# A change to a kernel

A Trainium2 kernel in raw Bass. Each change is traced through the code before it is run; then its result is given, and at the end why.

## The inputs

From the reference program:

~~~python
kernel_name = 'mk_sandwich_d4_jaxref_r8_18dee2'
~~~

The reference program's inputs, by name, type and shape:

~~~text
L0_attn_x: float32 [8, 256, 128]
L0_attn_qkv_w: float32 [128, 384]
L0_attn_qkv_b: float32 [384]
L0_attn_out_w: float32 [128, 128]
L0_attn_out_b: float32 [128]
L0_ffn_sg: float32 [352, 128]
L0_ffn_su: float32 [352, 128]
L0_ffn_sd: float32 [128, 352]
L0_ffn_rg: float32 [7, 352, 128]
L0_ffn_ru: float32 [7, 352, 128]
L0_ffn_rd: float32 [7, 128, 352]
L0_ffn_wr: float32 [7, 128]
L0_ffn_rb: float32 [7]
L1_attn_w_qkv: float32 [128, 384]
L1_attn_w_out: float32 [128, 128]
L1_attn_b_out: float32 [128]
L1_ffn_Wp1: float32 [128, 128]
L1_ffn_bp1: float32 [128]
L1_ffn_Wp2: float32 [128, 8]
L1_ffn_bp2: float32 [8]
L1_ffn_W1: float32 [8, 128, 256]
L1_ffn_b1: float32 [8, 256]
L1_ffn_W2: float32 [8, 256, 128]
L1_ffn_b2: float32 [8, 128]
L1_ffn_Wo: float32 [128, 128]
L1_ffn_bo: float32 [128]
L2_attn_Wq: float32 [128, 1024]
L2_attn_Wk: float32 [128, 256]
L2_attn_Wv: float32 [128, 256]
L2_attn_Wpost: float32 [1024, 128]
L2_ffn_Wp1: float32 [128, 128]
L2_ffn_bp1: float32 [128]
L2_ffn_Wp2: float32 [128, 8]
L2_ffn_bp2: float32 [8]
L2_ffn_W1: float32 [8, 128, 256]
L2_ffn_b1: float32 [8, 256]
L2_ffn_W2: float32 [8, 256, 128]
L2_ffn_b2: float32 [8, 128]
L2_ffn_Wo: float32 [128, 128]
L2_ffn_bo: float32 [128]
L3_attn_Wq: float32 [128, 128]
L3_attn_Wk: float32 [128, 128]
L3_attn_Wv: float32 [128, 128]
L3_attn_Wo: float32 [128, 128]
L3_ffn_centroid: float32 [8, 128]
L3_ffn_Wg: float32 [8, 128, 342]
L3_ffn_bg: float32 [8, 342]
L3_ffn_W1: float32 [8, 128, 342]
L3_ffn_b1: float32 [8, 342]
L3_ffn_W2: float32 [8, 342, 128]
L3_ffn_b2: float32 [8, 128]
~~~

## The kernel

This version passes the check below. Parts that the changes do not touch are left out, as marked.

~~~python
from contextlib import ExitStack
import numpy as np
import concourse.bass as bass
from concourse import mybir
F32 = mybir.dt.float32
F32R = mybir.dt.float32r
U32 = mybir.dt.uint32
I32 = mybir.dt.int32
BF16 = mybir.dt.bfloat16
ALU = mybir.AluOpType
ACT = mybir.ActivationFunctionType
AX = mybir.AxisListType.X
P = 128
SEQS = 8
SEQ = 256
T = SEQ // P
TILES = SEQS * T
NH = 16
NG = 4
# ... lines 20 to 25 left out
ROWS = 24
NE = 8
F_EXP = {0: 352, 3: 342}
FC = 3
RT = 4
RUN = RT * P
# ... lines 32 to 35 left out
        self.sem, self.per = sem, per
    def credit(self, eng):
        eng.sem_inc(self.sem, DEPTH * self.per)
    def at(self, i, c, back=0):
# ... lines 40 to 45 left out
        self.sem, self.sig, self.per, self.n = sem, Signal(sem, per), per, 0
# ... lines 47 to 95 left out
class Stage:
# ... lines 97 to 101 left out
        self.ps = ctx.enter_context(nc.psum_tensor(f"{name}_banks", [P, 8, BANK], F32))
    def sb(self, name, shape, dt=F32):
        return self.ctx.enter_context(self.nc.sbuf_tensor(f"{self.name}_{name}", shape, dt))
    def sem(self, name):
        self.sems.append(self.nc.alloc_semaphore(name=f"{self.name}_{name}"))
        return self.sems[-1]
# ... lines 108 to 145 left out
        last = norm.apply(nc, j, f[:, j, :], f[:, j, :])
# ... lines 147 to 149 left out
        last = nc.vector.tensor_tensor(x[:, tile0 + j, :], x[:, tile0 + j, :], f[:, j, :], ALU.add)
# ... lines 151 to 153 left out
        self.sem, self.n = sem, 0
# ... lines 155 to 159 left out
def attention8(nc, g, layer, key, prefetch=None, background=None, spare=None):
    causal, rope = layer == 0, layer == 1
    HS = 3 if causal else 4
    S = 2 * HS
# ... lines 164 to 169 left out
    with ExitStack() as ctx:
        st = Stage(nc, ctx, f"a{layer}")
        ps = st.ps
        at = columns(g.w[key], ATT8[layer])
# ... lines 174 to 179 left out
        yT = st.sb("yT", [P, SEQ])
# ... lines 181 to 198 left out
        loaded = g.loaded[key]
# ... lines 200 to 213 left out
        valid = range(SEQS)
        SLOTS = SEQS + 5
# ... lines 216 to 219 left out
        def half(k):
# ... lines 221 to 251 left out
        def _(pool):
# ... lines 253 to 262 left out
            def low(e, part):
                (_, gu_lo, down), (gu, full, rest) = weight_parts(spare, layer, e), raw_parts(spare, layer, e)
                gu_hi, r = weight_parts(spare, layer, e)[0], F_EXP[layer] - 2 * P
                if part < 2:
                    pool.wait_ge(gu_high, e + 1)
                    cols = slice(part * F_EXP[layer], (part + 1) * F_EXP[layer])
# ... lines 269 to 275 left out
            def step(s, u):
                i0, ip, i4 = s, s - 1, s - 5
                if causal and s - 3 in valid:
                    mask(s - 3, u)
                if spare and 0 <= s - 4 < NE and u in LOW:
                    low(s - 4, LOW[u])
                if u == 0 and i4 in valid:
                    pool.wait_ge(out_var, i4 + 1)
                    nc.gpsimd.tensor_tensor(rstd["out"][:, i4, :], var["out"][:, i4, :], g.minus_half[:, 0:T],
                                            ALU.pow).then_inc(out_rstd, 1)
                if u == (1 if causal else DI) and i0 in valid:
                    pool.wait_ge(in_var, i0 + 1)
                    nc.gpsimd.tensor_tensor(rstd["in"][:, i0, :], var["in"][:, i0, :], g.minus_half[:, 0:T],
                                            ALU.pow).then_inc(in_rstd, 1)
                if u == 2 and i0 < 4:
                    nc.gpsimd.memset(V[i0][:, :, :, DV:COLS], 0.0)
                    nc.gpsimd.memset(V[i0][:, :, :, D8:DV], 1.0).then_inc(constants, 1)
                if u == 2 and ip in valid and rope and ip >= 1:
                    pool.wait_ge(rot_ready, ip + 1)
                    pool.wait_ge(lo_ready, 2 * ip)
                    for k in range(2):
                        nc.gpsimd.tensor_tensor(qk[:, half(k)], qk[:, half(k)], rot[:, half(k)], ALU.add).then_inc(qk_ready, 1)
                if u == (3 if causal else 4) and ip in valid and ip >= 1:
                    pool.wait_ge(stack_ps, 4 * ip)
                    for k in range(2):
                        pool.wait_ge(hi_ready, 2 * ip + k + 1)
                        nc.gpsimd.tensor_tensor(lo[:, half(k)], qk[:, half(k)], hi[:, half(k)].bitcast(F32),
                                                ALU.subtract).then_inc(lo_ready, 1)
                if u == PX and i4 in valid:
                    pool.wait_ge(fn_ready, i4 + 1)
                    nc.gpsimd.tensor_tensor(x[:, T * i4:T * i4 + T, :], x[:, T * i4:T * i4 + T, :], f[i4 % 2][:, :, :],
                                            ALU.add).then_inc(x_done, 1)
# ... lines 308 to 314 left out
        def _(dve):
# ... lines 316 to 355 left out
            def step(s, u):
# ... lines 357 to 441 left out
        def _(act):
# ... lines 443 to 459 left out
            def stacked(i, n):
# ... lines 461 to 464 left out
                bank = ps[:, bank_stack(i, n), :].rearrange("p (g t) -> p g t", g=2)
# ... lines 466 to 490 left out
            def step(s, u):
                ip, i1, i2, i3 = s - 1, s - 2, s - 3, s - 4
                before = (s, u - 1) if u else (s - 1, S - 1)
                i, h, units = values_at(*before)
                if i in valid and units and units[-1] % 2 == 1:
                    to_sbuf(i, h, units[-1] // 2)
                if u == 1 and i3 == LASTS:
                    to_sbuf_last()
                if i2 in valid:
                    exps(i2, u)
                if u == 0 and ip in valid:
                    act.wait_ge(yT_ps, ip + 1)
                    if ip >= 1:
                        act.wait_ge(v_ps, ip)
                        act.wait_ge(rot_ps if rope else qk_ps, ip)
                    nc.scalar.activation(yT[:, :], ps[:, 0, 0:SEQ], ACT.Copy).then_inc(yT_ready, 1)
                if u == 0 and i2 in valid:
                    row(i2, 1)
                if u == MV and ip in valid and rope:
                    act.wait_ge(v_ps, ip + 1)
                    if ip < 4:
                        act.wait_ge(constants, ip + 1)
                    if ip >= 4:
                        act.wait_ge(pv_done, 4 * (ip - 3))
                    nc.scalar.activation(V[ip % 4][:, :, :, 0:D8],
                                         ps[:, 0, 0:SEQ].rearrange("p (t h d) -> p t h d", t=T, h=NH),
                                         ACT.Copy).then_inc(v_ready, 1)
                if u == (2 if causal or ip == 0 else 3) and ip in valid:
                    high(ip, 0)
                if u == (2 if ip == 0 else AK) and ip in valid:
                    high(ip, 1)
                if u == HS and i1 in valid:
                    row(i1, 0)
                if spare and u == 1 and 0 <= s - 4 < NE:
                    high_parts(s - 4)
                if ip in valid:
                    for n in stacks(u):
                        stacked(ip, n)
                if u == MO and i3 in valid:
                    act.wait_ge(cxT_ps, i3 + 1)
                    if i3 >= 1:
                        act.wait_ge(out_ps, i3)
                    nc.scalar.activation(cxT[:, :], ps[:, 7, 0:SEQ], ACT.Copy).then_inc(cxT_ready, 1)
# ... lines 534 to 537 left out
        def _(pe):
# ... lines 539 to 545 left out
            def scores(i1, i2, u):
# ... lines 547 to 565 left out
                for b in range(4):
                    if i2 in valid:
                        q, kk = QT[i2 % 3], KT[i2 % 3]
                        kt, gp = k // 2, k % 2
                        for x_ in range(2):
                            j = 2 * pair(i2, h) + x_
                            rows = slice(32 * j, 32 * j + ROWS + 1)
# ... lines 573 to 580 left out
                    if i1 in valid:
                        q, kk = QT[i1 % 3], KT[i1 % 3]
                        t, gp = (1, k - 1) if causal else (k // 2, k % 2)
                        for x_ in range(2):
                            j = 2 * pair(i1, h) + x_
                            rows = slice(32 * j, 32 * j + ROWS)
# ... lines 587 to 620 left out
            def values_last(kt):
                done = (HS - 1 if causal else 2) if kt == 0 else HS
# ... lines 623 to 658 left out
            def step(s, u):
# ... lines 660 to 680 left out
                if u == 1 and ip in valid:
# ... lines 682 to 692 left out
                    last.then_inc(v_ps, 1)
# ... lines 694 to 703 left out
                if ip in valid:
                    if 0 in stacks(u) and s == (3 if causal else 2):
                        busy(4, 7)
                    for n in stacks(u):
# ... lines 708 to 714 left out
                        if n == 1:
                            pe.wait_ge(v_ready, ip + 1)
                            if i1 in valid:
                                pe.wait_ge(mrow_ready, 2 * i1 + 1)
# ... lines 719 to 742 left out
            for s in range(SLOTS):
                for u in range(S):
# ... lines 745 to 752 left out
                    elif n and s == SEQS + 1:
                        pe.wait_ge(mrow_ready, 2 * (s - 3) + 2)
# ... lines 755 to 758 left out
def load_experts(eng, layer, src_gu, src_down, w, plane=None):
    n = ROUTED[layer]
    last_rows = ROWS_DOWN[layer] - (FC - 1) * P
    if n < NE:
        eng.dma_start(w["raw_gu"][:, :], src_gu[n, :, :]).then_inc(w["loaded"], 16)
        for c in range(FC):
            r = P if c < FC - 1 else last_rows
            eng.dma_start(w["raw_down"][0:r, c, :], src_down[n, c * P:c * P + r, :]).then_inc(w["loaded"], 16)
    eng.dma_start(w["gu_lo"][:, :, :].bitcast(F32), src_gu[0:n, :, :].rearrange("e p f -> p e f")).then_inc(w["loaded"], 16)
    if plane is not None:
        eng.dma_start(w["last_row"][:, :, :], plane.rearrange("p (e f) -> p e f", e=n)).then_inc(w["loaded"], 16)
    for c in range(FC):
        r = P if c < FC - 1 else last_rows
        eng.dma_start(w["down"][0:r, :, c, 1, :].bitcast(F32),
                      src_down[0:n, c * P:c * P + r, :].rearrange("e p d -> p e d")).then_inc(w["loaded"], 16)
def expert_weights(nc, ctx, layer):
    n, width = ROUTED[layer], 2 * F_EXP[layer]
    def sb(name, shape, dt=F32R):
        return ctx.enter_context(nc.sbuf_tensor(f"e{layer}_{name}", shape, dt))
# ... lines 778 to 784 left out
    w["loaded"] = ctx.enter_context(nc.semaphore(f"e{layer}_loaded"))
# ... lines 786 to 805 left out
ROW = P + 2
# ... lines 807 to 812 left out
def fill_rows(eng, g, layer, part, parts, done):
    n = dispatch_rows(layer) // P
    a, b = n * part // parts, n * (part + 1) // parts
    eng.dma_start(g.rows[layer][a:b, :, :].rearrange("n p c -> p n c"),
                  g.fill[:, :].rearrange("p (o c) -> p o c", o=1).to_broadcast([P, b - a, ROW])).then_inc(done, 16)
# ... lines 818 to 827 left out
def mixed_events(W):
# ... lines 829 to 837 left out
    for k in range(RUNS + 3):
        a, b, c, d = k, k - 1, k - 2, k - 3
        step = [("c_shift", c), ("c_res", c), ("c_scores", b), ("c_proj", a), ("stats", c), ("send", d - 1, 3),
# ... lines 841 to 851 left out
    at = events.index(("spot", RUNS - 1)) + 1
    events = events[:at] + [("slot", -2), ("slot", -1), ("gap", RUNS - 1)] + events[at:]
    return events + [("map", 0)] + [("slot", s) for s in range(W + 2)]
def experts(nc, g, layer, key, w, mix=None, out=None):
# ... lines 856 to 866 left out
    rows, acc = g.rows[layer], g.acc[layer]
    with ExitStack() as ctx:
        st = Stage(nc, ctx, f"m{layer}")
        ps = st.ps
        at = columns(g.w[key], MOE[layer])
        yrow = [st.sb(f"yrow{k}", [P, TILES, ROW]) for k in range(2)]
        yT = [st.sb(f"yT{k}", [P, RUN]) for k in range(2)]
# ... lines 874 to 892 left out
        before = st.sb("before", [P, NE, NE])
        upto = st.sb("upto", [P, NE, NE])
        last_of, taken, done, step, past = (st.sb(n, [P, NE]) for n in ("last_of", "taken", "done", "step", "past"))
# ... lines 896 to 931 left out
        loaded = g.loaded[key]
# ... lines 933 to 972 left out
        bank = 4 if by_distance else 7
# ... lines 974 to 997 left out
        def _(sp):
# ... lines 999 to 1001 left out
            for b in range(NB):
# ... lines 1003 to 1009 left out
                sp.dma_start(yb[b % YB][:, :], rows[n, :, :]).then_inc(block_loaded[b % YB], 16)
# ... lines 1011 to 1018 left out
        def _(pool):
# ... lines 1020 to 1028 left out
            def power(k, r, ready, done):
                pool.wait_ge(ready, r + 1)
                nc.gpsimd.tensor_tensor(rstd[k][:, tiles(r)], var[k][:, tiles(r)], g.minus_half[:, 0:RT],
                                        ALU.pow).then_inc(done, 1)
# ... lines 1033 to 1080 left out
        def _(dve):
            dve.wait_ge(loaded, 16)
# ... lines 1083 to 1105 left out
            def moments(k, r, src, done):
# ... lines 1107 to 1115 left out
                nc.vector.tensor_scalar(var[k][:, tiles(r)], mv[k][:, tiles(r), 1], EPS, None, ALU.add).then_inc(done, 1)
# ... lines 1117 to 1119 left out
            def less_last(e):
                dve.wait_ge(w["loaded"], w["parts"])
                raw_gu, _, _ = raw_parts(w, layer, e)
                nc.vector.tensor_tensor(raw_gu, raw_gu, w["last_row"][:, e, :], ALU.subtract).then_inc(less_ready, 1)
            def split(e):
# ... lines 1125 to 1130 left out
                nc.vector.tensor_tensor(down[0:r, 2, 1, :], raw_rest, down[0:r, 2, 0, :].bitcast(F32),
                                        ALU.subtract).then_inc(split_ready, 1)
# ... lines 1133 to 1157 left out
            def shifts(k, r, o, ready, done):
                dve.wait_ge(ready, r + 1)
                nc.vector.scalar_tensor_tensor(o[:, tiles(r)], mv[k][:, tiles(r), 0], -1.0, rstd[k][:, tiles(r)],
                                               ALU.mult, ALU.mult).then_inc(done, 1)
# ... lines 1162 to 1202 left out
            def gaps(r):
# ... lines 1204 to 1210 left out
                nc.vector.tensor_tensor(gap[k][:, :], best[:, :, 1], best[:, :, 0], ALU.subtract).then_inc(gap_ready, 1)
# ... lines 1212 to 1291 left out
            def low_y(i):
# ... lines 1293 to 1295 left out
                nc.vector.tensor_tensor(y_lo[i % 3][:, :], ps[:, 4, 0:P], y_hi[i % 3][:, :].bitcast(F32),
                                        ALU.subtract).then_inc(y_lo_ready, 1)
# ... lines 1298 to 1308 left out
            def low_hT(i):
# ... lines 1310 to 1312 left out
                nc.vector.tensor_tensor(hT_lo[i % 2][:, :, :], ps[:, 5, 0:FC * P].rearrange("p (c t) -> p c t", c=FC),
                                        hT_hi[i % 2][:, :, :].bitcast(F32), ALU.subtract).then_inc(hT_lo_ready, 1)
# ... lines 1315 to 1407 left out
        def _(act):
            nc.scalar.preload_act_table(ACT.Exp if by_distance else ACT.Silu)
            def high(e):
                r = down_rows_of[2]
                act.wait_ge(w["loaded"], w["parts"])
# ... lines 1413 to 1417 left out
                nc.scalar.activation(down[0:r, 2, 0, :], raw_rest, ACT.Copy).then_inc(hi_ready, 1)
            def normed(r, ready, done, o, src, k, by):
# ... lines 1420 to 1423 left out
                last.then_inc(done, 1)
            def high_y(i):
# ... lines 1426 to 1428 left out
                nc.scalar.activation(y_hi[i % 3][:, :], ps[:, 4, 0:P], ACT.Copy).then_inc(y_hi_ready, 1)
# ... lines 1430 to 1434 left out
            def high_hT(i):
# ... lines 1436 to 1438 left out
                nc.scalar.activation(hT_hi[i % 2][:, :, :], ps[:, 5, 0:FC * P].rearrange("p (c t) -> p c t", c=FC),
                                     ACT.Copy).then_inc(hT_hi_ready, 1)
            def results(i):
# ... lines 1442 to 1444 left out
                if kind == "shared":
                    nc.scalar.activation(shared[:, b, :], o, ACT.Copy).then_inc(second_ready, 1)
                elif by_distance:
                    if i >= 2:
                        act.wait_ge(result_ready, i - 1)
                    nc.scalar.activation(second[i % 2][:, :], o, ACT.Copy, scale=yb[b % YB][:, P + 1:P + 2]).then_inc(
                        second_ready, 1)
                else:
                    if b >= RB:
                        act.wait_ge(result_sent[b % RB], 16 * (b // RB))
                    nc.scalar.activation(result[b % RB][:, :], o, ACT.Copy).then_inc(second_ready, 1)
            for kind, r, *_ in events:
                if kind == "c_norm":
# ... lines 1458 to 1460 left out
                    nc.scalar.activation(cyT[:, :], ps[:, 0, :], ACT.Copy).then_inc(c_yT_ready, 1)
                if kind == "c_proj":
                    act.wait_ge(c_qk_ps, r + 1)
                    nc.scalar.activation(cqk[r % 2][:, :, :].rearrange("p (b t) c -> p b (t c)", b=2), ps[:, 2:4, :],
                                         ACT.Copy).then_inc(c_qk_ready, 1)
# ... lines 1466 to 1468 left out
                    nc.scalar.activation(cvT[r % 2][:, :], ps[:, 1, :], ACT.Copy).then_inc(c_v_ready, 1)
# ... lines 1470 to 1477 left out
                if kind == "c_zn":
# ... lines 1479 to 1481 left out
                    nc.scalar.activation(ccT[:, :], ps[:, 5, :], ACT.Copy).then_inc(c_cx_ready, 1)
# ... lines 1483 to 1487 left out
                if kind == "norm":
# ... lines 1489 to 1491 left out
                    nc.scalar.activation(yT[r % 2][:, :], ps[:, 7, :], ACT.Copy).then_inc(yT_ready, 1)
                    act.wait_ge(y_ready, r + 1)
                    n = P - 1 if by_distance else P
                    nc.scalar.activation(yrow[1][:, tiles(r), 0:n], yrow[0][:, tiles(r), 0:n], ACT.Copy).then_inc(copied, 1)
# ... lines 1496 to 1521 left out
        def _(pe):
            mm = nc.tensor.matmul
            pe.wait_ge(loaded, 16)
            if by_distance:
                pe.wait_ge(g.loaded[mix], 16)
# ... lines 1527 to 1537 left out
            def channel_projections(r):
# ... lines 1539 to 1547 left out
                mm(ps[:, 1, :], cat["wv"], cyT[:, :], start=True, stop=True).then_inc(c_v_ps, 1)
# ... lines 1549 to 1579 left out
            def ranks(r):
# ... lines 1581 to 1584 left out
                if not by_distance and r + 1 < RUNS:
                    pe.wait_ge(yT_ready, r + 2)
# ... lines 1587 to 1657 left out
            for kind, r, *_ in events:
# ... lines 1659 to 1673 left out
                if kind == "norm":
                    if r >= 1:
                        pe.wait_ge(yT_ready, r)
# ... lines 1677 to 1686 left out
                if kind == "router":
                    pe.wait_ge(yT_ready, r + 1)
# ... lines 1689 to 1729 left out
    at, off = {}, 0
    for name, width in names:
        at[name] = tensor[:, off:off + width]
# ... lines 1733 to 1735 left out
def selected_ffn(nc, g, layer, key, experts_dram, load_next=None):
    x = g.x
    with ExitStack() as ctx:
        st = Stage(nc, ctx, f"f{layer}")
        ps = st.ps
        wb = g.w[key]
        at = columns(wb, SEL)
# ... lines 1743 to 1751 left out
        yT = [st.sb(f"yT{k}", [P, SEQ]) for k in range(SEQS)]
# ... lines 1753 to 1761 left out
        loaded = g.loaded[key]
# ... lines 1763 to 1823 left out
        def _(dve):
            dve.wait_ge(loaded, 16)
            nc.vector.tensor_scalar(bo[:, :], at["bo"], 0.3, None, ALU.mult).then_inc(bo_ready, 1)
            def moments(k, of, src, done):
# ... lines 1828 to 1839 left out
                nc.vector.tensor_scalar(var[k][:, some, :], mv[k][:, some, :, 1], EPS, None, ALU.add).then_inc(done, 1)
            def in_moments(k):
                moments("in", [2 * k, 2 * k + 1], lambda i, j: x[:, i * T + j, :], in_var)
            def normed(i):
                dve.wait_ge(in_rstd, i // 2 + 1)
                for j in range(T):
                    last = nc.vector.tensor_scalar(y[i][:, j, :], x[:, i * T + j, :], mv["in"][:, i, j, 0:1],
                                                   rstd["in"][:, i, j:j + 1], ALU.subtract, ALU.mult)
# ... lines 1848 to 1858 left out
            nc.vector.tensor_scalar(y_last[:, :], x_last[:, :], last_mv[:, 0:1], last_rstd[:, 0:1], ALU.subtract,
# ... lines 1860 to 1876 left out
            for s in range(1, SEQS + 2):
# ... lines 1878 to 1885 left out
                if s - 2 in ahead:
# ... lines 1887 to 1890 left out
                    for j in range(T):
                        last = nc.vector.tensor_scalar(t[i % 2][:, j, :], f[i % 3][:, j, :], mv["out"][:, i, j, 0:1],
                                                       rstd["out"][:, i, j:j + 1], ALU.subtract, ALU.mult)
                    last.then_inc(t_ready, 1)
        @block.scalar
        def _(act):
            nc.scalar.preload_act_table(ACT.Gelu)
            act.wait_ge(loaded, 16)
            def to_sbuf(i):
                act.wait_ge(yT_ps, i + 1)
                nc.scalar.activation(yT[i][:, :], ps[:, i % 2, 0:SEQ], ACT.Copy).then_inc(yT_ready, 1)
# ... lines 1902 to 1911 left out
            nc.scalar.activation(y_lastT[:, :], ps[:, 6, 0:SEQS], ACT.Copy).then_inc(y_lastT_ready, 1)
# ... lines 1913 to 1929 left out
        def _(pe):
            mm = nc.tensor.matmul
            pe.wait_ge(loaded, 16)
            def turned(i):
                pe.wait_ge(y_ready, i + 1)
                if i >= 2:
                    pe.wait_ge(yT_ready, i - 1)
# ... lines 1937 to 1955 left out
            def first(i):
                pe.wait_ge(expert_loaded[i], 16)
                pe.wait_ge(yT_ready, i + 1)
                for c in range(2):
                    last = mm(ps[:, 2 + i % 2, c * SEQ:(c + 1) * SEQ], ex[i]["w1"][:, c * P:(c + 1) * P], yT[i][:, :],
# ... lines 1961 to 1987 left out
GQA = [("wq", NH * D64), ("wk", NG * P), ("wv", NG * D64), ("wpost", NH * D64)]
def grouped_attention(nc, g, key, head_rows_dram):
# ... lines 1990 to 1992 left out
    S = PAIRS
    x = g.x
    with ExitStack() as ctx:
        st = Stage(nc, ctx, "a2")
        ps = st.ps
# ... lines 1998 to 2004 stand in the diff
        sum_cols = st.sb("sum_cols", [P, NG, COLS])
        rowmax = [st.sb(f"rowmax{k}", [P, T, NG, 2, 2]) for k in range(2)]
        mrow = [st.sb(f"mrow{k}", [HG, SEQ], F32R) for k in range(2)]
        maxima = st.sb("maxima", [P, NG, 2, SEQ], F32R)
# ... lines 2009 to 2011 left out
        both = [st.sb(f"both{k}", [P, 2, SEQ]) for k in range(4)]
# ... lines 2013 to 2021 left out
        loaded, constants, maxima_clear = g.loaded[key], st.sem("constants_ready"), st.sem("maxima_clear")
        (in_var, in_rstd, y_ready, yT_ps, yT_ready, q_ps, q_hi, q_lo, k_ps, k_hi, k_lo, v_ps, v_ready) = (
            st.sem(n) for n in ("in_var", "in_rstd", "y_ready", "yT_ps", "yT_ready", "q_ps", "q_hi", "q_lo", "k_ps", "k_hi",
                                "k_lo", "v_ps", "v_ready"))
        (score_ps, rowmax_ready, max_ps, mrow_ready, sT_ps, exp_done, pv_ps, craw_ready, sums_ps, recip_ready, recip_out, factor_ready,
         cx_ready, out_ps, f_ready, out_var, out_rstd, fn_ready, x_done) = (st.sem(n) for n in (
# ... lines 2028 to 2033 stand in the diff
        SLOTS = SEQS + 5
        LAST = SEQS - 1
        def bank_q(i, n):
            return (2, 3, 4, 5)[n] if i == 0 else (0, 1, 1, 0)[n]
        def bank_k(i, n):
            return (6, 7)[n] if i == 0 else 1
# ... lines 2040 to 2042 left out
        def halves(bank):
            return ps[:, bank, :].rearrange("p (h t) -> p h t", h=2)
        @block.sync
        def _(sp):
            def place(i, j):
                sp.wait_ge(mrow_ready, NG * i + j + 1)
# ... lines 2049 to 2067 left out
            for s in range(SLOTS):
                if s - 3 in valid:
                    place(s - 3, NG - 1)
                if s - 4 in valid and s - 4 != LAST:
                    spread(s - 4)
                if s - 2 in valid:
                    for j in range(NG - 1):
# ... lines 2075 to 2080 stand in the diff
                pool.wait_ge(exp_done, n + 1)
                if n >= 4:
                    pool.wait_ge(sums_ps, (n - 4) // 2 + 1)
                p = probs[u % 4]
                nc.gpsimd.tensor_tensor(both[u % 4][:, :, :], p[:, :, 0, :], p[:, :, 1, :], ALU.add).then_inc(both_ready, 1)
            def step(s, u):
                i0, i4 = s, s - 5
                if s - 3 in valid:
                    key_halves(s - 3, u)
                if u == 1 and i0 in valid:
                    pool.wait_ge(in_var, i0 + 1)
                    nc.gpsimd.tensor_tensor(rstd["in"][:, i0, :], var["in"][:, i0, :], g.minus_half[:, 0:T],
                                            ALU.pow).then_inc(in_rstd, 1)
                if u == 2 and i4 in valid:
                    pool.wait_ge(out_var, i4 + 1)
                    nc.gpsimd.tensor_tensor(rstd["out"][:, i4, :], var["out"][:, i4, :], g.minus_half[:, 0:T],
                                            ALU.pow).then_inc(out_rstd, 1)
                if u == 4 and i4 in valid:
# ... lines 2099 to 2105 stand in the diff
        @block.vector
        def _(dve):
            def moments(k, i, src, done):
                for j in range(T):
# ... lines 2110 to 2117 left out
                nc.vector.tensor_scalar(var[k][:, i, :], mv[k][:, i, :, 1], EPS, None, ALU.add).then_inc(done, 1)
# ... lines 2119 to 2128 left out
            def low_q(i, n):
# ... lines 2130 to 2133 left out
                nc.vector.tensor_tensor(Q["lo"][i % 3][:, 2 * n:2 * n + 2, :], halves(bank_q(i, n)), o,
                                        ALU.subtract).then_inc(q_lo, 1)
            def low_k(i, n):
                dve.wait_ge(k_hi, 2 * i + n + 1)
                o = K["hi"][i % 3][:, 2 * n:2 * n + 2, :].bitcast(F32)
                nc.vector.tensor_tensor(K["lo"][i % 3][:, 2 * n:2 * n + 2, :], halves(bank_k(i, n)), o,
                                        ALU.subtract).then_inc(k_lo, 1)
# ... lines 2141 to 2151 left out
                nc.vector.tensor_tensor(c, c, halves(2 + n), ALU.mult).then_inc(cx_ready, 1)
            def reciprocals(i):
                dve.wait_ge(sums_ps, NG * i + NG)
                if i >= 1:
# ... lines 2156 to 2162 stand in the diff
                if u == 0 and i3 == LAST:
                    reciprocals(i3)
                if u == 1 and i4 in valid:
                    dve.wait_ge(out_ps, i4 + 1)
                    if i4 >= 2:
                        dve.wait_ge(x_done, i4 - 1)
                    o = ps[:, 0:T, 0:P] if i4 == LAST else ps[:, 1, 0:SEQ].rearrange("p (t d) -> p t d", t=T)
                    nc.vector.tensor_tensor(f[i4 % 2][:, :, :], o, y[i4 % 6][:, :, :], ALU.add).then_inc(f_ready, 1)
                    dve.wait_ge(f_ready, i4 + 1)
                    moments("out", i4, lambda j: f[i4 % 2][:, j, :], out_var)
                if u == 2 and i3 == LAST:
                    for n in range(NG):
                        normalised_last(n)
                if u == 2 and ip in valid:
                    low_q(ip, 0)
                    low_q(ip, 1)
                if u == 3 and ip in valid:
                    low_q(ip, 2)
                if u == 4 and ip in valid:
                    low_q(ip, 3)
# ... lines 2183 to 2185 left out
                if u == 6 and ip in valid and ip >= 2:
                    dve.wait_ge(v_ps, ip + 1)
# ... lines 2188 to 2195 left out
            def step(s, u):
                i0, i1, i3, i4 = s, s - 2, s - 4, s - 5
                finished(s, u)
                if i1 in valid:
                    dve.wait_ge(score_ps, S * i1 + u + 1)
                    if u == 0 and i1 >= 2:
                        dve.wait_ge(max_ps, NG * (i1 - 1))
                    j, n, b = u // 2, u % 2, bank_max(i1, u)
                    nc.vector.reduce_max(rowmax[i1 % 2][:, :, j, :, n].rearrange("p t h -> p h t"),
                                         ps[:, b:b + 2, :].rearrange("p h (t k) -> p h t k", t=T), AX).then_inc(rowmax_ready, 1)
                if u == 0 and i0 in valid:
                    moments("in", i0, lambda j: x[:, i0 * T + j, :], in_var)
                    if i0 == 0:
                        constant_columns()
                if u == 1 and i3 in valid and i3 != LAST:
                    reciprocals(i3)
                if u == 2 and i0 in valid:
                    dve.wait_ge(in_rstd, i0 + 1)
                    if i0 >= 6:
                        dve.wait_ge(f_ready, i0 - 5)
                    for j in range(T):
                        last = nc.vector.tensor_scalar(y[i0 % 6][:, j, :], x[:, i0 * T + j, :], mv["in"][:, i0, j, 0:1],
                                                       rstd["in"][:, i0, j:j + 1], ALU.subtract, ALU.mult)
                    last.then_inc(y_ready, 1)
                if u == 3 and i4 in valid:
                    dve.wait_ge(out_rstd, i4 + 1)
                    for j in range(T):
                        last = nc.vector.tensor_scalar(f[i4 % 2][:, j, :], f[i4 % 2][:, j, :], mv["out"][:, i4, j, 0:1],
                                                       rstd["out"][:, i4, j:j + 1], ALU.subtract, ALU.mult)
                    last.then_inc(fn_ready, 1)
            for s in range(SLOTS):
                for u in range(S):
                    step(s, u)
# ... lines 2229 to 2234 stand in the diff
                    act.wait_ge(sT_ps, S * (i - 2))
                nc.scalar.activation(Q["hi"][i % 3][:, 2 * n:2 * n + 2, :], halves(bank_q(i, n)), ACT.Copy).then_inc(q_hi, 1)
            def high_k(i, n):
                act.wait_ge(k_ps, 2 * i + n + 1)
                nc.scalar.activation(K["hi"][i % 3][:, 2 * n:2 * n + 2, :], halves(bank_k(i, n)), ACT.Copy).then_inc(k_hi, 1)
            def row(i, j):
# ... lines 2241 to 2245 left out
                nc.scalar.activation(mrow[j % 2][:, :], ps[0:HG, 0, 0:SEQ], ACT.Copy, scale=-1.0).then_inc(mrow_ready, 1)
            def finished(s, u):
                ip, i1, i2 = s - 1, s - 2, s - 3
                if u == 1 and ip in valid:
                    act.wait_ge(yT_ps, ip + 1)
                    if i2 in valid:
# ... lines 2252 to 2258 stand in the diff
                    row(i1, (u - 3) // 2)
                if ip in valid:
                    if u == 2:
                        high_q(ip, 0)
# ... lines 2263 to 2270 left out
                    if u == 6 and ip < 2:
                        act.wait_ge(v_ps, ip + 1)
                        nc.scalar.activation(V[ip][:, :, :, :], ps[:, 0, :].rearrange("p (t g d) -> p t g d", t=T, g=NG),
                                             ACT.Copy).then_inc(v_ready, 1)
            def to_sbuf(i, u):
# ... lines 2276 to 2278 left out
                nc.scalar.activation(craw[i % 2][:, u, :], ps[:, 6, 0:SEQ], ACT.Copy).then_inc(craw_ready, 1)
            def step(s, u):
                i2 = s - 3
                finished(s, u)
                if i2 in valid:
                    act.wait_ge(sT_ps, S * i2 + u + 1)
                    if u >= 4 or i2 >= 1:
                        n = S * i2 + u - 4
                        act.wait_ge(sums_ps, n // 2 + 1)
                        act.wait_ge(pv_ps, n + 1)
                    nc.scalar.activation(probs[u % 4][:, :, :, :].rearrange("p h t q -> p h (t q)"), ps[:, 4:6, :], ACT.Exp,
                                         scale=SCALE).then_inc(exp_done, 1)
                i, v = (i2, u - 1) if u else (i2 - 1, S - 1)
                if i in valid:
                    to_sbuf(i, v)
            for s in range(SLOTS):
                for u in range(S):
                    step(s, u)
        @block.tensor
        def _(pe):
            mm = nc.tensor.matmul
            pe.wait_ge(loaded, 16)
            def busy(n, bank):
                for _ in range(n):
                    mm(ps[:, bank, 0:P], g.ident[:, :], g.ident[:, :], start=True, stop=True)
            busy(10, 1)
            def maxima_scores(i, u):
# ... lines 2306 to 2314 left out
                for t in range(T):
                    for h in range(2):
                        rows = slice(D64 * h, D64 * h + D64)
                        last = mm(ps[:, b + h, t * SEQ:(t + 1) * SEQ], Q["hi"][p][rows, u, t * P:(t + 1) * P],
                                  K["hi"][p][rows, j, :], start=True, stop=True)
                last.then_inc(score_ps, 1)
            def scores(i, u):
# ... lines 2322 to 2329 left out
                for h in range(2):
                    r = slice(D64 * h, D64 * h + D64)
                    mm(halves(4 + h), ones_row[r, :], maxima[r, j, n:n + 1, :].to_broadcast([D64, T, SEQ]),
                       start=True, stop=False)
                for kt in range(T):
                    keys = slice(kt * P, (kt + 1) * P)
                    for k_part, q_part in (("hi", "hi"), ("hi", "lo"), ("lo", "hi")):
                        for h in range(2):
                            rows = slice(D64 * h, D64 * h + D64)
                            last = mm(ps[:, 4 + h, kt * SEQ:(kt + 1) * SEQ], K[k_part][p][rows, j, keys],
                                      Q[q_part][p][rows, u, :], start=False, stop=k_part == "lo" and kt == T - 1)
# ... lines 2341 to 2363 left out
                last.then_inc(sums_ps, 1)
            def row_maxima(i, j):
                pe.wait_ge(rowmax_ready, S * i + 2 * j + 2)
                for t in range(T):
# ... lines 2368 to 2385 stand in the diff
                pe.wait_ge(rowmax_ready, S * SEQS)
                pe.wait_ge(exp_done, S * SEQS)
                for j in range(NG):
                    for n in range(2):
# ... lines 2390 to 2392 left out
            def post_last():
                pe.wait_ge(mrow_ready, NG * SEQS)
# ... lines 2395 to 2409 left out
            def step(s, u):
# ... lines 2411 to 2420 left out
                if u == 0:
                    if i2 in valid:
                        pe.wait_ge(mrow_ready, NG * i2 + 3)
# ... lines 2424 to 2439 left out
                if u == 1 and ip in valid:
                    pe.wait_ge(yT_ready, ip + 1)
                    if i2 in valid:
                        pe.wait_ge(mrow_ready, NG * i2 + 4)
# ... lines 2444 to 2449 left out
                if u in (2, 4, 6) and i1 in valid:
                    if NG * i1 + u // 2 - 1:
                        pe.wait_ge(mrow_ready, NG * i1 + u // 2 - 1)
# ... lines 2453 to 2463 left out
                if u == 3 and ip in valid:
                    if ip >= 1:
                        pe.wait_ge(q_lo, NG * ip + 3)
                    if i1 in valid:
                        pe.wait_ge(mrow_ready, NG * i1 + 1)
# ... lines 2469 to 2473 left out
                    project_k(ip, 1)
                if u == 5:
                    if ip in valid:
                        if ip >= 1:
# ... lines 2478 to 2487 stand in the diff
                for u in range(S):
                    step(s, u)
ATT8 = {
    0: [("wqk", 2 * P), ("wv", P), ("wo", P), ("vb", P), ("ob", P), ("qkb", 2)],
    1: [("wqk", 2 * P), ("wrot", 2 * P), ("wv", P), ("wo", P), ("ob", P), ("cos", 2 * SEQ), ("sin", 2 * SEQ)],
# ... lines 2493 to 2495 left out
def program(nc, a, out_dram):
    g = Globals()
    with ExitStack() as ctx:
        def sb(name, shape, dt=F32):
            return ctx.enter_context(nc.sbuf_tensor(name, shape, dt))
# ... lines 2501 to 2506 left out
        g.rows = {k: nc.dram_tensor(f"rows{k}", [dispatch_rows(k) // P, P, ROW], F32).ap() for k in (0, 3)}
        g.acc = {k: nc.dram_tensor(f"acc{k}", [2, TOKENS, P], F32).ap() for k in (0, 3)}
# ... lines 2509 to 2512 left out
        g.w = {"ffn1": sb("w_ffn1", a["ffn1"].shape)}
        before_ffn1 = ctx.enter_context(ExitStack())
        def sb_early(name):
            return before_ffn1.enter_context(nc.sbuf_tensor(name, a[name.removeprefix("w_")].shape, F32))
        g.spread, g.masks, g.pick = sb_early("spread"), sb_early("masks"), sb_early("pick")
        g.w |= {k: sb_early(f"w_{k}") for k in early[:-1]}
        g.loaded = {k: ctx.enter_context(nc.semaphore(f"loaded_{k}")) for k in early + late + ("shared", "first")}
# ... lines 2520 to 2522 left out
        def load_small(sp, names):
            for k in names:
                sp.dma_start(g.w[k][:, :], a[k]).then_inc(g.loaded[k], 16)
        def load_x(sp, k):
            tiles = slice(2 * T * k, 2 * T * k + 2 * T)
# ... lines 2528 to 2541 left out
        def load_rest(sp):
            sp.dma_start(g.ident[:, :], a["ident"]).then_inc(g.loaded["first"], 16)
            sp.dma_start(g.ones_rows[:, :], a["ones_rows"]).then_inc(g.loaded["first"], 16)
            sp.dma_start(g.w["att0"][:, :], a["att0"]).then_inc(g.loaded["att0"], 16)
            load_x(sp, 1)
            sp.dma_start(g.spread[:, :, :], a["spread"]).then_inc(g.loaded["shared"], 16)
            sp.dma_start(g.masks[:, 0:1, :], a["masks"][:, 0:1, :]).then_inc(g.loaded["shared"], 16)
            sp.dma_start(g.pick[:, :], a["pick"]).then_inc(g.loaded["shared"], 16)
# ... lines 2550 to 2560 left out
        g.w |= {k: sb(f"w_{k}", a[k].shape) for k in late}
# ... lines 2562 to 2568 left out
def packed(inputs):
    f32 = lambda k: np.asarray(inputs[k], np.float32)
    rows = lambda v: np.broadcast_to(v, (P, v.shape[-1]))
    cols = lambda v: v.reshape(-1, P).T
# ... lines 2573 to 2599 left out
    a["att0"] = np.hstack([f32("L0_attn_qkv_w"), f32("L0_attn_out_w"), rows(f32("L0_attn_qkv_b")[2 * P:]),
                           rows(f32("L0_attn_out_b")), cols(f32("L0_attn_qkv_b")[:2 * P])])
# ... lines 2602 to 2608 left out
    a["att1"] = np.hstack([qkv1[:, :2 * P], turned, qkv1[:, 2 * P:], f32("L1_attn_w_out"), rows(f32("L1_attn_b_out")),
                           cos, sin])
    for k in (1, 2):
        c = lambda n: f32(f"L{k}_ffn_{n}")
        a[f"ffn{k}"] = np.hstack([c("Wp1"), cols(c("bp1")), c("Wp2"), rows(c("bp2")), c("Wo"), rows(c("bo"))])
# ... lines 2614 to 2616 left out
    wk = f32("L2_attn_Wk").reshape(P, NG, 1, D64)
    post = f32("L2_attn_Wpost").reshape(NH // 2, P, P).transpose(1, 0, 2).reshape(P, NH * D64)
    a["att2"] = np.hstack([f32("L2_attn_Wq"), np.broadcast_to(wk, (P, NG, 2, D64)).reshape(P, NG * P),
# ... lines 2620 to 2623 left out
    iota = rows(np.arange(NE, dtype=np.float32))
    t = lambda k: f32(k).T
    pad = lambda v, n: np.pad(v, [(0, n - v.shape[0])] + [(0, 0)] * (v.ndim - 1))
# ... lines 2627 to 2631 left out
    a["moe0"] = np.hstack([pad(f32("L0_ffn_wr"), NE).T, rows(logit_bias), iota])
# ... lines 2633 to 2639 left out
def kernel(**inputs):
# ... lines 2641 to 2644 left out
    shape = (SEQS, SEQ, P)
# ... lines 2646 to 2650 left out
~~~

## The check

Each version is built for the chip and then run in the instruction-level simulator with its race detector on. The run must end, and the outputs must be finite and agree with the reference within bounds. A version can fail by a data race, a semaphore race, a deadlock, NaN or inf, wrong values, a read of memory that it has not written, or a refusal by the build. The simulator fills memory that was never written with NaN and refuses most reads of bytes that still belong to an earlier tile.

## Change 1, to the kernel above

~~~diff
--- before.py
+++ after.py
@@ -1998,7 +1998,10 @@
         at = columns(g.w[key], GQA)
         y = [st.sb(f"y{k}", [P, T, P]) for k in range(6)]
         f = [st.sb(f"f{k}", [P, T, P]) for k in range(2)]
-        yT = st.sb("yT", [P, SEQ])
+        yT_hi, yT_lo = st.sb("yT_hi", [P, SEQ], F32R), st.sb("yT_lo", [P, SEQ], F32R)
+        w_in = {n: at[n].shape[1] for n in ("wk", "wq", "wv")}
+        w_hi = {n: st.sb(f"{n}_hi", [P, cols], F32R) for n, cols in w_in.items()}
+        w_lo = {n: st.sb(f"{n}_lo", [P, cols], F32R) for n, cols in w_in.items()}
         Q = {part: [st.sb(f"q_{part}{k}", [P, PAIRS, SEQ], F32R) for k in range(3)] for part in ("hi", "lo")}
         K = {part: [st.sb(f"k_{part}{k}", [P, NG, SEQ], F32R) for k in range(3)] for part in ("hi", "lo")}
         V = [st.sb(f"V{k}", [P, T, NG, D64]) for k in range(3)]
@@ -2028,6 +2031,10 @@
              "score_ps", "rowmax_ready", "max_ps", "mrow_ready", "sT_ps", "exp_done", "pv_ps", "craw_ready", "sums_ps",
              "recip_ready", "recip_out", "factor_ready", "cx_ready", "out_ps", "f_ready", "out_var", "out_rstd", "fn_ready", "x_done"))
         both_ready, head_rows_loaded, factor_ps = (st.sem(n) for n in ("both_ready", "head_rows_loaded", "factor_ps"))
+        w_hi_ready, w_lo_ready, yT_lo_ready = (st.sem(n) for n in ("w_hi_ready", "w_lo_ready", "yT_lo_ready"))
+        PIECES = [("wq", 0), ("wq", 1), ("wk", 0), ("wv", 0)]
+        def piece(n, k):
+            return slice(k * 512, (k + 1) * 512) if n == "wq" else slice(0, w_in[n])
         mrow_placed = [st.sem(f"mrow_placed{k}") for k in range(NG)]
         steps = Count(st.sem("dve_steps"))
         valid = range(SEQS)
@@ -2075,6 +2082,7 @@
                         place(s - 2, j)
         @block.gpsimd
         def _(pool):
+            pool.wait_ge(loaded, 16)
             nc.gpsimd.memset(maxima[:, :, :, :].bitcast(F32), 0.0).then_inc(maxima_clear, 1)
             def key_halves(i, u):
                 n = S * i + u
@@ -2099,7 +2107,14 @@
                     pool.wait_ge(fn_ready, i4 + 1)
                     nc.gpsimd.tensor_tensor(x[:, T * i4:T * i4 + T, :], x[:, T * i4:T * i4 + T, :], f[i4 % 2][:, :, :],
                                             ALU.add).then_inc(x_done, 1)
-            for s in range(SLOTS):
+            for k, (n, half) in enumerate(PIECES):
+                pool.wait_ge(w_hi_ready, k + 1)
+                cols = piece(n, half)
+                nc.gpsimd.tensor_tensor(w_lo[n][:, cols], at[n][:, cols], w_hi[n][:, cols].bitcast(F32),
+                                        ALU.subtract).then_inc(w_lo_ready, 1)
+                if k == 0:
+                    step(0, 1)
+            for s in range(1, SLOTS):
                 for u in range(S):
                     step(s, u)
             pool.wait_ge(x_done, SEQS)
@@ -2156,7 +2171,15 @@
                     dve.wait_ge(recip_out, 16 * HG * i)
                 nc.vector.reciprocal(recip[:, :], ps[:, 7, 0:SEQ]).then_inc(recip_ready, 1)
             def finished(s, u):
-                ip, i3, i4 = s - 1, s - 4, s - 5
+                ip, i2, i3, i4 = s - 1, s - 3, s - 4, s - 5
+                if u == 1 and ip in valid:
+                    dve.wait_ge(yT_ready, ip + 1)
+                    if i2 in valid:
+                        dve.wait_ge(mrow_ready, NG * i2 + 4)
+                    if ip >= 1:
+                        dve.wait_ge(v_ps, ip)
+                    nc.vector.tensor_tensor(yT_lo[:, :], ps[:, 0, SEQ:2 * SEQ], yT_hi[:, :].bitcast(F32),
+                                            ALU.subtract).then_inc(yT_lo_ready, 1)
                 if u == 0 and i4 in valid and i4 != LAST:
                     normalised(i4, 2)
                     normalised(i4, 3)
@@ -2229,6 +2252,10 @@
         @block.scalar
         def _(act):
             nc.scalar.preload_act_table(ACT.Exp)
+            act.wait_ge(loaded, 16)
+            for n, half in PIECES:
+                cols = piece(n, half)
+                nc.scalar.activation(w_hi[n][:, cols], at[n][:, cols], ACT.Copy).then_inc(w_hi_ready, 1)
             def high_q(i, n):
                 act.wait_ge(q_ps, NG * i + n + 1)
                 if n == 0 and i >= 3:
@@ -2252,7 +2279,7 @@
                         act.wait_ge(max_ps, NG * i2 + 4)
                     if ip >= 1:
                         act.wait_ge(v_ps, ip)
-                    nc.scalar.activation(yT[:, :], ps[:, 0, SEQ:2 * SEQ], ACT.Copy).then_inc(yT_ready, 1)
+                    nc.scalar.activation(yT_hi[:, :], ps[:, 0, SEQ:2 * SEQ], ACT.Copy).then_inc(yT_ready, 1)
                 if u == 1 and i2 in valid:
                     row(i2, 3)
                 if u in (3, 5, 7) and i1 in valid:
@@ -2368,18 +2395,31 @@
                     last = nc.tensor.transpose(ps[0:HG, 0, t * P:(t + 1) * P],
                                                rowmax[i % 2][:, t, j, :, :].rearrange("p h n -> p (h n)"), g.ident[:, :])
                 last.then_inc(max_ps, 1)
+            def project(w, i, bank, n, done):
+                if i == 0:
+                    pe.wait_ge(w_lo_ready, {("wq", 0): 1, ("wq", 1): 2}.get((w, n // 2), 3))
+                if n == 0 and w == "wq":
+                    pe.wait_ge(yT_lo_ready, i + 1)
+                for h in range(2):
+                    cols = slice((2 * n + h) * P, (2 * n + h + 1) * P)
+                    o = ps[:, bank, h * SEQ:(h + 1) * SEQ]
+                    mm(o, w_hi[w][:, cols], yT_hi[:, :], start=True, stop=False)
+                    mm(o, w_lo[w][:, cols], yT_hi[:, :], start=False, stop=False)
+                    last = mm(o, w_hi[w][:, cols], yT_lo[:, :], start=False, stop=True)
+                last.then_inc(done, 1)
             def project_q(i, n):
-                for h in range(2):
-                    o = 2 * n + h
-                    last = mm(ps[:, bank_q(i, n), h * SEQ:(h + 1) * SEQ], at["wq"][:, o * P:(o + 1) * P], yT[:, :],
-                              start=True, stop=True)
-                last.then_inc(q_ps, 1)
+                project("wq", i, bank_q(i, n), n, q_ps)
             def project_k(i, n):
-                for h in range(2):
-                    o = 2 * n + h
-                    last = mm(ps[:, bank_k(i, n), h * SEQ:(h + 1) * SEQ], at["wk"][:, o * P:(o + 1) * P], yT[:, :],
-                              start=True, stop=True)
-                last.then_inc(k_ps, 1)
+                project("wk", i, bank_k(i, n), n, k_ps)
+            def project_v(i):
+                if i == 0:
+                    pe.wait_ge(w_lo_ready, 4)
+                for t in range(T):
+                    o, rows = ps[:, 0, t * SEQ:(t + 1) * SEQ], slice(t * P, (t + 1) * P)
+                    mm(o, yT_hi[:, rows], w_hi["wv"][:, :], start=True, stop=False)
+                    mm(o, yT_hi[:, rows], w_lo["wv"][:, :], start=False, stop=False)
+                    last = mm(o, yT_lo[:, rows], w_hi["wv"][:, :], start=False, stop=True)
+                last.then_inc(v_ps, 1)
             def factors_last():
                 pe.wait_ge(head_rows_loaded, 16)
                 pe.wait_ge(recip_ready, LAST + 1)
@@ -2478,10 +2518,7 @@
                             pe.wait_ge(q_lo, NG * ip + 4)
                         if i1 in valid:
                             pe.wait_ge(mrow_ready, NG * i1 + 2)
-                        for t in range(T):
-                            last = mm(ps[:, 0, t * SEQ:(t + 1) * SEQ], yT[:, t * P:(t + 1) * P], at["wv"],
-                                      start=True, stop=True)
-                        last.then_inc(v_ps, 1)
+                        project_v(ip)
                 if s == 2:
                     busy(2, 7)
             for s in range(SLOTS):
~~~

### Trace

1. The diff, in order.
- Tiles: `yT` goes. `yT_hi`, `yT_lo` [P,256] and `w_hi`, `w_lo` for wk (512), wq (1024), wv (256) come in, all F32R.
- Semaphores: `w_hi_ready`, `w_lo_ready`, `yT_lo_ready`, plus `PIECES` and `piece`.
- Pool: waits for `loaded`, computes `w_lo`, and runs `step(0, 1)` alone for slot 0.
- DVE: new `yT_lo` subtract from PSUM bank 0, columns 256:512, at u == 1.
- ACT: waits for `loaded`, four copies into `w_hi`. Its yT copy now writes `yT_hi`.
- PE: q, k and v projections become three F32R products each, through `project` and `project_v`.

2. Shapes. GQA gives wq 16·64 = 1024, wk 4·128 = 512, wv 4·64 = 256. `piece("wq",0)` is 0:512, `piece("wq",1)` is 512:1024; wk and wv are whole. `project("wq", i, bank, n)` uses columns (2n+h)·128: n = 0,1 reach 0:512 and n = 2,3 reach 512:1024. `project("wk")` with n = 0,1 covers 0:512. In `project_v` the stationary operand is `yT_hi[:, rows]` (128 columns) and the moving one 256 columns, giving a 256-wide output. Two halves fill one 2 KiB bank exactly.

3. Weight waits. Pool increments `w_lo_ready` after wq0, wq1, wk, wv: 1, 2, 3, 4. PE waits 1 for q with n//2 = 0, 2 for n//2 = 1, 3 for wk, 4 for v. Each Pool piece first waits `w_hi_ready >= k + 1`, so `w_lo_ready` also covers the matching `w_hi`. For i ≥ 1 there is no wait, but PE has already passed 1 to 4 during i = 0. Both weight sets are written once, so no later overwrite exists.

4. Does dropping most of Pool slot 0 lose anything? In `step(0, u)`, s-3 and i4 = -5 are invalid for all u; only `if u == 1 and i0 in valid` acts. That is the kept call, which produces `in_rstd` 1. It comes after piece 0, which needs ACT copy 0 and `loaded`. ACT's copies depend on nothing from PE or DVE. DVE's `moments("in", 0)` supplies `in_var` 1 without Pool. DVE at (0,2) gets `in_rstd`. Then Pool finishes three pieces and enters s = 1. No cycle appears at start-up. The memset comes later than before, but it still signals `maxima_clear`.

5. Who writes `yT_hi` before the DVE reads it? ACT does at u == 1, with `then_inc(yT_ready, 1)`; DVE waits `yT_ready >= ip + 1`. First trip s = 1: value 1, and DVE reads bank 0, columns 256:512, after ACT has finished. PE meanwhile is held by `pe.wait_ge(yT_lo_ready, i + 1)` at q piece 0.

6. Bank conflict on bank 0? The Trainium skill's PSUM page says ACT and DVE reads of one bank and quadrant collide even at disjoint columns. After the yT copy ACT runs `row(i2, 3)`, reading `ps[0:HG, 0, 0:SEQ]`. At s = 4, i2 = 1: DVE waits `mrow_ready >= 4·1 + 4 = 8`, which is row(1,3) complete. At s = 3, i2 = 0, it waits 4. At s = 8, i2 = 5, it waits 24. For s = 1, 2, i2 is invalid and there is no such row. ACT's next bank-0 reads are `high_q(ip, 0)`, behind `q_ps`, and `row(i1, 0)` at u == 3, behind PE work issued after u == 1. Both stand behind the `yT_lo_ready` wait provided q piece 0 is the u == 1 projection.

7. Is that proviso supported? Lines 2444 to 2449 are left out. The u == 1 block waits `yT_ready` and `mrow_ready, NG * i2 + 4`, exactly the guard for reusing bank 0, and `bank_q(i, 0)` is 0 for i ≥ 1. ACT calls `high_q(ip, 0)` at u == 2, while `project_k(ip, 1)` appears near u == 4. The printed lines point to q0 first, so k and v inherit its wait through in-order PE issue.

8. Overwrite of the y pair. ACT waits `v_ps >= ip` before the next `yT_hi`. `project_v` at u == 5 is the last PE user, its last product reads `yT_lo`, and the TensorE page states that matmuls complete in order. DVE's earlier read of `yT_hi` precedes `yT_lo_ready`, which precedes the q projections and so v_ps. DVE itself waits `v_ps >= ip` before rewriting `yT_lo`. At s = 8 both require 7, supplied by ip = 6. Both tiles are closed.

9. Can the new DVE wait close a cycle? At (s,1) DVE needs ACT's yT copy and row(i2,3). These need `yT_ps`, `v_ps` from slot s-1, and `max_ps` 4·i2+4. That last needs `rowmax_ready` 8·i2+8, and DVE reduced sequence i2 in slot s-1. `y_ready` also came in slot s-1 at u = 2. ACT's exp at (s,0) depends on PE and Pool work; Pool's `in_var` wait at (s,1) is met by DVE at (s,0). PE then needs DVE for `yT_lo`, at the top of DVE's u = 1 work, before its `out_ps` and `score_ps` waits. The final drain slots have ip invalid and keep their old waits. Lines 2411 to 2420 are unseen, but no printed back edge appears.

10. Accumulation. Per half: start=True, then two with start=False. The second half's start clears bank bits, but half one is complete and its data stays. No other matmul is placed inside either sequence, so no open group is cut. Old yT or maxima bits are cleared by the first product.

11. Operands. PE gets F32R on both sides. Pool's subtract has only SBUF operands and F32 views of `hi`; DVE's subtract has one PSUM input and writes SBUF. ACT writes F32R from SBUF or PSUM. Loop names `n`, `k`, `cols` do not capture anything: printed inner helpers assign or receive their own. `finished` now defines i2 as s-3.

12. Numbers. hi·hi + lo·hi + hi·lo drops only lo·lo, the scheme the scores already use. The v product has the same three terms. The loss should be near fp32 rounding; later routing is the sensitive consumer.

13. Space. Growth is 2·1792·4 + 2048 - 1024 = 15360 bytes per partition. The whole total cannot be formed, since many global tiles are left out. The printed a2 tiles with visible sizes come to roughly 140 KiB with Q at 48 KiB and K at 24 KiB, so the limit is not shown to be crossed, though this stays the main uncertainty. Three more semaphores are a small addition.

14. Weighing. No certain fault was found. The riskiest access is DVE's read of bank 0 next to ACT's row read, closed by `dve.wait_ge(mrow_ready, NG * i2 + 4)` and, towards PE, by `pe.wait_ge(yT_lo_ready, i + 1)`. What remains is SBUF space and an unseen PE order. The forecast is that the version passes.

Verdict before the run: it passes the check (chance of passing: 77 in 100).

### Result

The version passed the check. It also gave the right result on a Trainium2 chip.

## Why change 1 passed

A near version failed with a data race:

~~~text
PsumBankConflict: PSUM bank conflict (core 0): DVE READ(a2_banks) and the earlier PE WRITE(a2_banks) both use PSUM bank 0, partitions 0-31, and nothing orders them: the earlier instruction is PE instruction #3552 and engine DVE is only synchronized with PE instructions through #3544.
Prior Instruction I-13563 :  PE Matmult out=[dt.float32@a2_banks_set:[[4096, 128], [1, 256]]] in=[dt.float32r@a2_yT_hi_set:[[256, 128], [1, 256]], dt.float32r@a2_wq_lo_set:[[1024, 128], [1, 128]]] start_tensor_calc=False stop_tensor_calc=False tile_size=(128, 128) tile_position=(0, 0) 
[cut]
~~~

From that version to this one:

~~~diff
--- before.py
+++ after.py
@@ -2172,5 +2172,13 @@
                 nc.vector.reciprocal(recip[:, :], ps[:, 7, 0:SEQ]).then_inc(recip_ready, 1)
             def finished(s, u):
-                ip, i3, i4 = s - 1, s - 4, s - 5
+                ip, i2, i3, i4 = s - 1, s - 3, s - 4, s - 5
+                if u == 1 and ip in valid:
+                    dve.wait_ge(yT_ready, ip + 1)
+                    if i2 in valid:
+                        dve.wait_ge(mrow_ready, NG * i2 + 4)
+                    if ip >= 1:
+                        dve.wait_ge(v_ps, ip)
+                    nc.vector.tensor_tensor(yT_lo[:, :], ps[:, 0, SEQ:2 * SEQ], yT_hi[:, :].bitcast(F32),
+                                            ALU.subtract).then_inc(yT_lo_ready, 1)
                 if u == 0 and i4 in valid and i4 != LAST:
                     normalised(i4, 2)
@@ -2189,10 +2197,4 @@
                     for n in range(NG):
                         normalised_last(n)
-                if u == 1 and ip in valid:
-                    dve.wait_ge(yT_ready, ip + 1)
-                    if ip >= 1:
-                        dve.wait_ge(v_ps, ip)
-                    nc.vector.tensor_tensor(yT_lo[:, :], ps[:, 0, SEQ:2 * SEQ], yT_hi[:, :].bitcast(F32),
-                                            ALU.subtract).then_inc(yT_lo_ready, 1)
                 if u == 2 and ip in valid:
                     low_q(ip, 0)
@@ -2397,4 +2399,6 @@
                 if i == 0:
                     pe.wait_ge(w_lo_ready, {("wq", 0): 1, ("wq", 1): 2}.get((w, n // 2), 3))
+                if n == 0 and w == "wq":
+                    pe.wait_ge(yT_lo_ready, i + 1)
                 for h in range(2):
                     cols = slice((2 * n + h) * P, (2 * n + h + 1) * P)
@@ -2402,6 +2406,4 @@
                     mm(o, w_hi[w][:, cols], yT_hi[:, :], start=True, stop=False)
                     mm(o, w_lo[w][:, cols], yT_hi[:, :], start=False, stop=False)
-                    if n == 0 and h == 0:
-                        pe.wait_ge(yT_lo_ready, i + 1)
                     last = mm(o, w_hi[w][:, cols], yT_lo[:, :], start=False, stop=True)
                 last.then_inc(done, 1)
~~~

The weak place is PSUM bank 0. The DVE takes `yT_lo` from `ps[:, 0, SEQ:2 * SEQ]`, and for `i >= 1` `bank_q(i, 0)` is 0, so the first q projection writes that same bank. `pe.wait_ge(yT_lo_ready, i + 1)` now stands before all products of the `wq`, `n == 0` projection.

In the near version this wait stood under `if n == 0 and h == 0`, after the `w_hi`·`yT_hi` and `w_lo`·`yT_hi` products. It protected the read of `yT_lo` but not the bank. The message names a PE matmul with inputs `a2_wq_lo` and `a2_yT_hi` in bank 0, the second of those early products, with the DVE read unordered against it. For `i == 0` the bank is 2, so that sequence did not show the clash.

The deciding rule is in the Trainium skill's PSUM page: two engines must not use one bank and quadrant together, even at disjoint columns. The message applies it by bank and partitions (bank 0, partitions 0-31). The other neighbours in bank 0, the row-maximum transposes and ACT's `row(i2, 3)`, are held off by `dve.wait_ge(mrow_ready, NG * i2 + 4)`. The near DVE code lacked it; whether that gap alone would fail was not run.

The trace in hindsight. The forecast was right. Steps 5 and 6 decided it: PE held before q piece 0, and ACT's row read finished before the DVE read. Step 13 is false at "roughly 140 KiB": the a2 tiles whose full shapes are printed, the new ones included, add to 120.25 KiB, with `sum_cols` left out because COLS is not printed. Its growth of 15360 bytes recounts correctly.

Steps 6 and 7 rested on left-out lines for q piece 0 being issued first at u == 1. The pass settles that doubt for the simulator, as well as the space doubt, since the kernel built. It also gave the right result on the chip.

To carry over. When a new engine reads a PSUM bank that a later matmul group reuses, check that the producer's wait stands before the group's first write to that bank, not merely before the matmul that consumes the read's result.
